# A change to a kernel

A Trainium2 kernel in raw Bass. Each change is traced through the code before it is run; then its result is given, and at the end why.

## The inputs

From the reference program:

~~~python
kernel_name = 'mk_gnn_ffn_d2_gnn_r8_d1d545'
~~~

The reference program's inputs, by name, type and shape:

~~~text
x: float32 [1024, 512]
src: int32 [17408]
dst: int32 [17408]
L0_gnn_Wq: float32 [512, 512]
L0_gnn_bq: float32 [512]
L0_gnn_Wk: float32 [512, 512]
L0_gnn_bk: float32 [512]
L0_gnn_Wv: float32 [512, 512]
L0_gnn_bv: float32 [512]
L0_ffn_gate_w: float32 [512, 8]
L0_ffn_gate_b: float32 [8]
L0_ffn_w1: float32 [8, 512, 256]
L0_ffn_b1: float32 [8, 256]
L0_ffn_w2: float32 [8, 256, 512]
L0_ffn_b2: float32 [8, 512]
L1_gnn_W1: float32 [512, 1024]
L1_gnn_b1: float32 [1024]
L1_gnn_W2: float32 [1024, 512]
L1_gnn_b2: float32 [512]
L1_gnn_eps: float32 [1]
L1_ffn_Wq: float32 [512, 512]
L1_ffn_bq: float32 [512]
L1_ffn_Wk: float32 [512, 512]
L1_ffn_bk: float32 [512]
L1_ffn_Wv: float32 [512, 512]
L1_ffn_bv: float32 [512]
L1_ffn_Wo: float32 [512, 512]
L1_ffn_bo: float32 [512]
L1_ffn_g1: float32 [512]
L1_ffn_beta1: float32 [512]
L1_ffn_g2: float32 [512]
L1_ffn_beta2: float32 [512]
L1_ffn_Wg: float32 [512, 8]
L1_ffn_bg: float32 [8]
L1_ffn_W1: float32 [8, 512, 256]
L1_ffn_b1: float32 [8, 256]
L1_ffn_W2: float32 [8, 256, 512]
L1_ffn_b2: float32 [8, 512]
~~~

## The kernel

This version passes the check below. Parts that the changes do not touch are left out, as marked.

~~~python
import concourse.bass as bass
from concourse import mybir
F32 = mybir.dt.float32
F32R = mybir.dt.float32r
F16 = mybir.dt.float16
I32 = mybir.dt.int32
U32 = mybir.dt.uint32
ALU = mybir.AluOpType
ACT = mybir.ActivationFunctionType
X_AXIS = mybir.AxisListType.X
Copy, Identity = ACT.Copy, ACT.Identity
P = 128
def ds(i, n=1):
    return bass.ds(i, n)
def build(nc, a, out, ctx):
    N, D = a["x"].shape
    NE = a["src"].shape[0]
    NT, KT = N // P, D // P
    HALF = N // 2
    EC = NE // P
    NEXP, _, HID = a["L0_ffn_w1"].shape
    HB = HID // P
    GB = a["L1_gnn_W1"].shape[1] // P
# ... lines 24 to 30 stand in the diff
    EDGE_BLOCKS = EC + NT
    COUNT_GROUPS = EDGE_BLOCKS // 4
    STEPS_OF = EDGE_BLOCKS + 1
    RING = 8
# ... lines 35 to 37 left out
    def const(name, shape, dt):
        size = 2 if dt == F16 else 4
        for s in shape[1:]:
            size *= s
        t = nc.alloc_sbuf_tensor_at(name, shape, dt, offset=place[0])
        place[0] += (size + 31) // 32 * 32
        return t
    ident = const("ident", [P, P], F32)
# ... lines 46 to 48 left out
    stats = const("stats", [P, NT, 6], F32)
# ... lines 50 to 66 left out
    gates = const("gates", [P, NT, NEXP], F32)
    gtmp = const("gtmp", [P, NT, NEXP], F32)
# ... lines 69 to 91 left out
    edges128 = const("edges128", [P, BLOCKS[0] + 1], F32)
    token1 = const("token1", [P, 2, NT], F32)
    spare1 = const("spare1", [P, BLOCKS[0]], F32)
    blocks_of, block_end, block_start = (const(n, [P, NEXP], F32) for n in ("blocks_of", "block_end", "block_start"))
    expert_f = const("expert_f", [P, BLOCKS[0]], F32)
    expert_i = const("expert_i", [P, BLOCKS[0]], I32)
    gather_i = const("gather_i", [P, BLOCKS[0]], U32)
    scatter_i = const("scatter_i", [P, BLOCKS[0]], U32)
# ... lines 100 to 107 stand in the diff
    raw_offset = place[0]
    RAW = const("RAW", [P, 4, D], F32)
    wh_offset = place[0]
    WH = const("WH", [P, 8, D], F32R)
    wl_offset = place[0]
    WL = const("WL", [P, 8, D], F32R)
    X = const("X", [P, NT, D], F32)
# ... lines 115 to 118 left out
    def arena(name, shape, dt, kb):
        return nc.alloc_sbuf_tensor_at(name, shape, dt, offset=A0 + int(kb * K))
# ... lines 121 to 153 left out
    XN = arena("XN", [P, NT, D], F32, 32)
# ... lines 155 to 157 left out
    W2R = arena("W2R", [P, NEXP, HB, D], F32, 80)
    W2L = arena("W2L", [P, NEXP, HB, D], F32R, 80)
    W2H = nc.alloc_sbuf_tensor_at("W2H", [P, NEXP, HB, D], F32R, offset=wh_offset)
    B1 = nc.alloc_sbuf_tensor_at("B1", [P, NEXP, HID], F32, offset=raw_offset)
# ... lines 162 to 167 stand in the diff
    BHH = arena("BHH", [P, 2, HB, P], F32R, 128)
    BHL = arena("BHL", [P, 2, HB, P], F32R, 130)
    BY = arena("BY", [P, 2, D], F32, 132)
    YT = arena("YT", [P, 2, NT, D], F32, 0)
    cmp4 = arena("cmp4", [P, 2, NT, NEXP, NEXP], F32, 128)
    lane_of = arena("lane_of", [P, 2 * NT, P], F16, 132)
    column_of = arena("column_of", [P, 2 * NT, BLOCKS[0]], F16, 118)
    reached = arena("reached", [P, 2 * NT, BLOCKS[0] + 1], F32, 119)
    inside = arena("inside", [P, 2 * NT, BLOCKS[0]], F32, 120.5)
    position = arena("position", [P, NT, NEXP], F32, 122)
    over = arena("over", [P, NEXP, NEXP], F32, 122.5)
    past = arena("past", [P, BLOCKS[0], NEXP], F32, 123)
    XNH = arena("XNH", [P, NT, D], F32R, 48)
    XNL = arena("XNL", [P, NT, D], F32R, 64)
# ... lines 182 to 196 left out
    VF = nc.alloc_sbuf_tensor_at("VF", [P, 2, HALF], F32, offset=wl_offset + 4 * D * 4)
    WO = [(WH[:, 3, :], WL[:, 3, :]), (WL[:, 6, :], WL[:, 7, :])]
    rows1 = nc.alloc_sbuf_tensor_at("rows1", [P, 2, D], F32, offset=raw_offset)
    assert A0 + 136 * K <= nc.sbuf_usable_end, (A0, nc.sbuf_usable_end)
    PS = nc.alloc_psum_tensor("PS", [P, 8, 512], F32)
    def banks(b, n=2):
# ... lines 203 to 209 stand in the diff
    def sem(name):
        return nc.alloc_semaphore(name)
    x_in, edges_in, cols0_in, cols_in = [sem(f"x_in{h}") for h in range(2)], sem("edges_in"), sem("cols0_in"), sem("cols_in")
    row0_in, rows1_in = sem("row0_in"), sem("rows1_in")
    setup, tabled = sem("setup"), sem("tabled")
    sort_dve, sort_ps = sem("sort_dve"), sem("sort_ps")
    edges_laned, edges_stepped, edges_moved = sem("edges_laned"), sem("edges_stepped"), sem("edges_moved")
    rows_ready, columns_ready, columns_used = sem("rows_ready"), sem("columns_ready"), sem("columns_used")
    act_columned, distanced = sem("act_columned"), sem("distanced")
    counted_act, counted_dve = sem("counted_act"), sem("counted_dve")
    raw_in = [sem(f"raw_in{s}") for s in range(4)]
    w_hi, w_ready = sem("w_hi"), sem("w_ready")
    gw_hi, gw_ready = sem("gw_hi"), sem("gw_ready")
    def stage_semaphores(stage, names, **rings):
        one = {n: sem(f"{stage}_{n}") for n in names.split()}
        more = {n: [sem(f"{stage}_{n}{i}") for i in range(k)] for n, k in rings.items()}
        return {**one, **more}
    LN = stage_semaphores("norm", "dve var root xn")
    TR = stage_semaphores("xt", "ps hi done")
    Q0 = stage_semaphores("qkv0", "ps hi v_ps v_hi v_done s_ps s_done bias", lo=2)
# ... lines 230 to 236 stand in the diff
        return 6 * which + order.index(what) + 1
    G = stage_semaphores("gnn", "hi lo diag chi clo ps rt_hi rt_lo h_ps mh y_ps featsum relu ml yfree", c_in=2)
    B = stage_semaphores("att1", "bq scaled q_ps q_hi q_lo k_ps k_hi k_lo v_ps v_f vt_ps v_hi v_lo s_ps mx exp rden norm "
                         "cx_hi cx_lo y_ps yfree x_saved", q_twice=2, t_ps=2, t_hi=2, t_lo=2, pv_ps=2)
    F = stage_semaphores("fin", "scaled n1 beta done out")
    wq = {0: a["L0_gnn_Wq"], 1: a["L1_ffn_Wq"]}
    wk = {0: a["L0_gnn_Wk"], 1: a["L1_ffn_Wk"]}
    def colblock(w, n):
        return w.rearrange("(k p) n -> p k n", p=P)[:, :, ds(n * P, P)]
# ... lines 246 to 261 left out
    def _(sp):
        def wait(s, value):
            sp.wait_ge(s, value)
            if not isinstance(value, int):
                sp.nop(nofuse=True)
        def load(u, dst_ap, src_ap, s, j):
            if j is None or j >= 4:
                wait(w_ready, u - 3)
            sp.dma_start(dst_ap, src_ap).then_inc(raw_in[s], 16)
        pt = "(p c) -> p c"
        sp.dma_start(src_i[:, :], a["src"].rearrange(pt, p=P)).then_inc(edges_in, 16)
        sp.dma_start(dst_i[:, :], a["dst"].rearrange(pt, p=P)).then_inc(edges_in, 16)
        for h in range(2):
            sp.dma_start(X[:, 4 * h:4 * h + 4, :],
                         a["x"][h * HALF:(h + 1) * HALF, :].rearrange("(t p) d -> p t d", p=P)).then_inc(x_in[h], 16)
        with nc.allow_non_contiguous_dma(reason="biases, one feature per partition"):
            sp.dma_start(bq0[:, :], a["L0_gnn_bq"].rearrange("(k p) -> p k", p=P)).then_inc(cols0_in, 16)
# ... lines 279 to 284 stand in the diff
            load(8 + k, RAW[:, k, :], a["L0_gnn_Wv"][k * P:(k + 1) * P, :], k, 8 + k)
        sp.dma_start(row0[:, :], a["L0_gnn_bv"].partition_broadcast(P)).then_inc(row0_in, 16)
        with nc.allow_non_contiguous_dma(reason="biases, one feature per partition"):
            for t, n in ((gb1, "L1_gnn_b1"), (bq1, "L1_ffn_bq"), (bk1, "L1_ffn_bk"), (bv1, "L1_ffn_bv")):
                sp.dma_start(t[:, :], a[n].rearrange("(k p) -> p k", p=P)).then_inc(cols_in, 16)
            for m, n in enumerate(("L0_ffn_gate_w", "L1_ffn_Wg")):
                sp.dma_start(gw[:, m, :, :], a[n].rearrange("(k p) e -> p k e", p=P)).then_inc(cols_in, 16)
        for m, n in enumerate(("L0_ffn_gate_b", "L1_ffn_bg")):
            sp.dma_start(gbias[:, m, :], a[n].partition_broadcast(P)).then_inc(cols_in, 16)
        sp.dma_start(eps1[:, 0:1], a["L1_gnn_eps"].partition_broadcast(P)).then_inc(cols_in, 16)
        wait(w_ready, U_GNN)
        def expert_biases(n):
            sp.dma_start(B1[:, :, :].rearrange("p e h -> p (e h)"),
                         a[n].rearrange("e h -> (e h)").partition_broadcast(P)).then_inc(M["b1_in"], 16)
        def load_w1(w1):
            for e in range(NEXP):
                sp.dma_start(W1R[:, e, :, :], w1[e].rearrange("(k p) h -> p k h", p=P)).then_inc(M["w_in"][e // 4], 16)
        def load_w2(which, w2, first, last):
            for half, w2_share in enumerate((96, 32)):
                wait(M["w_in"][half], which * (64 + w2_share) + 64)
# ... lines 305 to 311 stand in the diff
        def results(which):
            total = sum(BLOCKS[:which + 1])
# ... lines 314 to 322 stand in the diff
            sp.dma_start(counts_d[t * P:(t + 1) * P, :], CT[:, t, :]).then_inc(A["stored"], 16)
        expert_biases("L0_ffn_b1")
        for m, n in enumerate(("L0_ffn_b2", "L1_ffn_b2")):
            sp.dma_start(b2[:, m, :], a[n]).then_inc(cols_in, 16)
        wait(A["m1"], NT)
        load_w1(a["L0_ffn_w1"])
        wait(A["av_ps"], NT)
        load_w2(0, a["L0_ffn_w2"], 0, 6)
# ... lines 331 to 341 stand in the diff
            for par in range(2):
                wait(G["clo"], 2 * i + par + 1)
                gcount_in(2 * i + par + 2, par)
        wait(M["h_b1"], BLOCKS[0])
        with sp.Fori(0, 2) as g:
            for n in range(4):
                load(U_GNN + 8 * g + n, raw3(n), colblock(a["L1_gnn_W1"], 4 * g + n), n, None)
            for n in range(4):
                load(U_GNN + 8 * g + 4 + n, RAW[:, n, :], a["L1_gnn_W2"][ds((4 * g + n) * P, P), :], n, None)
        wait(G["featsum"], 2)
        sp.dma_start(row0[:, :], a["L1_ffn_bo"].partition_broadcast(P)).then_inc(row0_in, 16)
# ... lines 353 to 358 left out
        def queries_twice(hp, half):
            wait(B["q_lo"], 4 * hp + 2 * half + 2)
            q = slice(half * HALF, (half + 1) * HALF)
            for t in (AQH, AQL):
                sp.dma_start(f(t[DH:P, 0, q]), f(t[0:DH, 0, q])).then_inc(B["q_twice"][half], 16)
                sp.dma_start(f(t[0:DH, 1, q]), f(t[DH:P, 1, q])).then_inc(B["q_twice"][half], 16)
# ... lines 365 to 367 left out
        sp.dma_start(x_d[:, :], X[:, :, :].rearrange("p t d -> p (t d)")).then_inc(B["x_saved"], 16)
# ... lines 369 to 382 left out
        sp.dma_start(X[:, :, :].rearrange("p t d -> p (t d)"), x_d[:, :]).then_inc(B["x_saved"], 16)
        wait(B["y_ps"], NT * KT)
        wait(w_ready, U_END)
        for j, n in enumerate(("L1_ffn_g1", "L1_ffn_beta1")):
            sp.dma_start(rows1[:, j, :], a[n].partition_broadcast(P)).then_inc(rows1_in, 16)
        wait(B["bq"], 4)
        sp.dma_start(row0[:, :], a["L1_ffn_beta2"].partition_broadcast(P)).then_inc(row0_in, 16)
# ... lines 390 to 396 left out
        wait(M["acc"], 2 * NT)
        sp.dma_start(g2_row[:, :], a["L1_ffn_g2"].partition_broadcast(P)).then_inc(rows1_in, 16)
        for t in range(NT):
            wait(F["done"], t + 1)
            sp.dma_start(out[t * P:(t + 1) * P, :], X[:, t, :]).then_inc(F["out"], 16)
        wait(F["out"], 16 * NT)
    @block.gpsimd
    def _(gp):
        def wait(s, value):
            gp.wait_ge(s, value)
            if not isinstance(value, int):
                gp.nop(nofuse=True)
        gp.memset(ident[:, :], 0.0).then_inc(setup, 1)
        gp.memset(lower[:, :, :], 1.0).then_inc(setup, 1)
        gp.memset(before16[:, :], 0.0).then_inc(setup, 1)
        gp.memset(ones16[:, :], 1.0).then_inc(setup, 1)
        gp.iota(edges128[:, :], pattern=[[P, BLOCKS[0] + 1]], base=0, channel_multiplier=0,
                allow_small_or_imprecise_dtypes=True).then_inc(setup, 1)
        gp.iota(blocks16[:, :], pattern=[[1, STEPS_OF]], base=0, channel_multiplier=0,
                allow_small_or_imprecise_dtypes=True).then_inc(setup, 1)
        gp.iota(lanes1[:, :], pattern=[[1, P]], base=1, channel_multiplier=0,
                allow_small_or_imprecise_dtypes=True).then_inc(setup, 1)
        gp.iota(columns16[:, :], pattern=[[1, N]], base=0, channel_multiplier=0,
# ... lines 420 to 426 stand in the diff
                         base=0, pattern=[[-1, P]], channel_multiplier=1).then_inc(setup, 1)
        gp.affine_select(out=lower[:, :, :], in_=lower[:, :, :], compare_op=ALU.is_gt, fill=0.0,
                         base=0, pattern=[[1, NEXP], [-1, NEXP]], channel_multiplier=0).then_inc(setup, 1)
# ... lines 430 to 438 stand in the diff
            if scaled is not None:
                gp.tensor_scalar(RAW[:, raw, :], RAW[:, raw, :], DH ** -0.5, None, ALU.mult).then_inc(B["scaled"], 1)
                wait(B["scaled"], scaled + 1)
            wh = WH[:, slot, :] if wh is None else wh
            wl = WL[:, slot, :] if wl is None else wl
            gp.tensor_copy(wh, RAW[:, raw, :]).then_inc(w_hi, 1)
            wait(w_hi, u + 1)
            gp.tensor_tensor(wl, RAW[:, raw, :], f(wh), ALU.subtract).then_inc(w_ready, 1)
        def expert_lo(which):
            for e in range(POOL_LO[which]):
                wait(M["w_hi"], 2 * NEXP * which + e + 1)
                gp.tensor_tensor(W1L[:, e, :, :], W1R[:, e, :, :], f(W1H[:, e, :, :]), ALU.subtract).then_inc(M["w_lo"], 1)
# ... lines 451 to 464 stand in the diff
                if b + 5 < n:
# ... lines 466 to 474 stand in the diff
            wait(G["h_ps"], 4 * g)
            for n in range(4):
                split(U_GNN + 8 * g + n, U_GNN // 4 + 2 * g, n, n)
            wait(G["y_ps"], NT * g)
            for n in range(4):
                split(U_GNN + 8 * g + 4 + n, U_GNN // 4 + 2 * g + 1, n, 4 + n)
        wait(G["y_ps"], 2 * NT)
        def att_split(hp, j):
# ... lines 483 to 488 left out
            elif hp >= 2:
                wait(B["y_ps"], NT * (hp - 1))
# ... lines 491 to 495 left out
        def normalise(i):
            wait(B["rden"], i + 1)
            gp.tensor_scalar(AP_[:, i % 4, :], AP_[:, i % 4, :], rden[:, i % 4:i % 4 + 1], None,
                             ALU.mult).then_inc(B["norm"], 1)
# ... lines 500 to 517 left out
    def _(act):
        def wait(s, value):
            act.wait_ge(s, value)
            if not isinstance(value, int):
                act.nop(nofuse=True)
        def copy(dst, src, s, **kw):
            act.activation(dst, src, Copy, **kw).then_inc(s, 1)
        def root(turn):
            act.wait_ge(LN["var"], turn + 1)
            act.activation(rstd[:, :], ve[:, :], ACT.Sqrt).then_inc(LN["root"], 1)
# ... lines 528 to 548 left out
                got = act.activation(edge_steps[:, q % 2, j, 0:STEPS_OF], blocks16[:, :], ACT.Sign,
                                     bias=edge_step[:, 4 * q + j:4 * q + j + 1])
            got.then_inc(edges_stepped, 1)
        for i in range(2 * KT):
# ... lines 553 to 558 stand in the diff
            if i:
                steps()
            steps()
        for t in range(NT):
            act.wait_ge(Q0["v_ps"], t + 1)
            copy(VH[:, t, :], PS[:, t % 4, :], Q0["v_hi"])
            steps()
            steps()
        for t in range(NT):
            act.wait_ge(Q0["s_ps"], t + 1)
            copy(SR[:, t, :], banks((4, 0)[t % 2]), Q0["s_done"], scale=-D ** -0.5)
# ... lines 570 to 579 left out
        def column(i):
# ... lines 581 to 583 left out
            act.activation(act_columns[:, i % 4, :], distance[:, i % 2, :], ACT.Relu, bias=1.0, scale=-1.0).then_inc(act_columned, 1)
# ... lines 585 to 597 left out
        def no_edge(half, par):
# ... lines 599 to 602 left out
            act.activation(PEN[:, par, :], CT[:, t, :], ACT.Relu, bias=neg_col[:, 0:1], scale=-NEG).then_inc(A["penalty"], 1)
# ... lines 604 to 629 left out
        def moe(turn, which):
            def w1_hi(e):
                act.wait_ge(M["w_in"][e // 4], which * (160, 96)[e // 4] + 64)
                copy(W1H[:, e, :, :], W1R[:, e, :, :], M["w_hi"])
            def w2_hi(e):
                act.wait_ge(M["w_in"][e // 6], (which + 1) * (160, 96)[e // 6])
# ... lines 636 to 652 left out
            else:
                act.wait_ge(B["y_ps"], NT * KT)
# ... lines 655 to 659 left out
            if which == 0:
                act.wait_ge(M["gate_dve"], 4)
                act.activation(gtmp[:, :, :], gtmp[:, :, :], ACT.Exp).then_inc(M["g_exp"], 1)
# ... lines 663 to 666 left out
            first, n = which * BLOCKS[0], BLOCKS[which]
            def rows_hi(b):
# ... lines 669 to 671 left out
                act.wait_ge(M["x_ps"], g + 1)
                copy(BTH[:, g % 2, :, :], PS[:, g % 2, :].rearrange("p (k n) -> p k n", k=KT), M["x_hi"])
            def gelu(b):
                g = first + b
                act.wait_ge(M["h_b1"], g + 1)
                act.activation(BH[:, g % 2, :], BH[:, g % 2, :], ACT.Gelu).then_inc(M["gelu"], 1)
            def hidden_hi(b):
                g = first + b
                if g >= 2:
                    act.wait_ge(M["y_ps"], g - 1)
                act.wait_ge(M["t_ps"], g + 1)
                copy(BHH[:, g % 2, :, :], PS[:, 4 + g % 2, 0:HID].rearrange("p (k n) -> p k n", k=HB), M["t_hi"])
            def out_rows(b):
                g = first + b
# ... lines 686 to 692 stand in the diff
            for b in range(n):
                hidden_hi(b)
                if b + 2 < n:
# ... lines 696 to 702 left out
            copy(gatesT[0:NEXP, :], PS[0:NEXP, 4:6, :].rearrange("p a b -> p (a b)"), M["gt"])
# ... lines 704 to 712 left out
        for t in range(NT):
            act.wait_ge(LN["xn"], NT * 2 + t + 1)
# ... lines 715 to 720 left out
        for g in range(2):
            for n in range(4):
# ... lines 723 to 725 left out
                act.activation(MF[:, n % 2, :], banks(2 * (n % 2)), ACT.Relu,
                               bias=gb1[:, ds(4 * g + n)]).then_inc(G["relu"], 1)
# ... lines 728 to 764 left out
        def context_hi(g):
            hp, c, h = g // 4, (g // 2) % 2, g % 2
            act.wait_ge(B["pv_ps"][1], g + 1)
            if hp:
                act.wait_ge(B["y_ps"], NT * (hp - 1) + 4 * c + 4)
# ... lines 770 to 803 left out
    def _(v):
        def lo(dst, src, hi, s):
            v.tensor_tensor(dst, src, f(hi), ALU.subtract).then_inc(s, 1)
        def lo_biased(dst, src, bias, hi, s):
            v.scalar_tensor_tensor(out=dst, in0=src, scalar=bias, in1=f(hi), op0=ALU.add, op1=ALU.subtract).then_inc(s, 1)
        def norm_stats(turn, t, x):
            seen = turn * (2 * NT + 4) + 2 * t
            v.bn_stats(stats[:, t, :], x).then_inc(LN["dve"], 1)
            v.wait_ge(LN["dve"], seen + 1)
            v.bn_aggr(mv[:, t, :], stats[:, t, :]).then_inc(LN["dve"], 1)
        def norm_root(turn):
            done = turn * (2 * NT + 4) + 2 * NT
            v.wait_ge(LN["dve"], done)
            v.tensor_scalar(ve[:, :], mv[:, :, 1], 1e-5, None, ALU.add).then_inc(LN["var"], 1)
            v.wait_ge(LN["root"], turn + 1)
            v.reciprocal(inv[:, :], rstd[:, :]).then_inc(LN["dve"], 1)
            v.wait_ge(LN["dve"], done + 1)
            v.scalar_tensor_tensor(out=sq[:, :], in0=inv[:, :], scalar=-0.5, in1=inv[:, :],
                                   op0=ALU.mult, op1=ALU.mult).then_inc(LN["dve"], 1)
            v.wait_ge(LN["dve"], done + 2)
            v.tensor_tensor(ve[:, :], sq[:, :], ve[:, :], ALU.mult).then_inc(LN["dve"], 1)
            v.wait_ge(LN["dve"], done + 3)
            v.scalar_tensor_tensor(out=rstd[:, :], in0=ve[:, :], scalar=1.5, in1=inv[:, :],
                                   op0=ALU.add, op1=ALU.mult).then_inc(LN["dve"], 1)
            v.wait_ge(LN["dve"], done + 4)
        def normalise_rows(turn, src, dst):
            norm_root(turn)
            for t in range(NT):
                v.tensor_scalar(dst[:, t, :], src[:, t, :], mv[:, t, 0:1], rstd[:, t:t + 1],
                                ALU.subtract, ALU.mult).then_inc(LN["xn"], 1)
        def transposed(turn, th=XTH, tl=XTL):
            for t in range(NT):
                v.wait_ge(TR["hi"], NT * turn + t + 1)
                lo(tl[:, :, t * P:(t + 1) * P], PS[:, t % 4, :].rearrange("p (k n) -> p k n", k=KT),
                   th[:, :, t * P:(t + 1) * P], TR["done"])
        sorts = [0]
        def sort(ins):
            ins.then_inc(sort_dve, 1)
# ... lines 842 to 848 stand in the diff
        sort(v.tensor_tensor(in_tile[:, :, :], tile_f[:, :].unsqueeze(1).to_broadcast(per_tile),
                             blocks16[:, 0:NT].unsqueeze(2).to_broadcast(per_tile), ALU.is_equal))
        in_flat = in_tile[:, :, :].rearrange("p t c -> p (t c)")
# ... lines 852 to 854 left out
        v.tensor_tensor(tile_count16[:, :], seen[:, :, EC - 1], seen_before[:, :, 0], ALU.subtract).then_inc(sort_dve, 1)
# ... lines 856 to 933 left out
        v.tensor_tensor(X[:, :, :], X[:, :, :], row0[:, :].unsqueeze(1).to_broadcast([P, NT, D]), ALU.add).then_inc(Q0["bias"], 1)
# ... lines 935 to 950 left out
        def mask(half, par):
# ... lines 952 to 956 left out
            v.scalar_tensor_tensor(out=SM[:, par, :], in0=CT[:, t, :], scalar=1.0, in1=SR[:, t, :],
                                   op0=ALU.min, op1=ALU.mult).then_inc(A["m1"], 1)
# ... lines 959 to 962 left out
        def p_lo(half, par):
            t = 2 * half + par
            if t >= 2:
                v.wait_ge(A["done"], t - 1)
# ... lines 967 to 970 left out
        def residual(half, par):
# ... lines 972 to 975 left out
            v.scalar_tensor_tensor(out=x, in0=PS[:, par, :], scalar=rden[:, par:par + 1], in1=x,
                                   op0=ALU.mult, op1=ALU.add).then_inc(A["done"], 1)
            v.wait_ge(A["done"], t + 1)
# ... lines 979 to 992 left out
        def moe(turn, which, acc):
# ... lines 994 to 1008 left out
            def own(ins):
                ins.then_inc(M["gate_dve"], 1)
                steps[0] += 1
# ... lines 1012 to 1017 left out
            def wide(t):
                return t.unsqueeze(2).to_broadcast([P, NT, NEXP])
# ... lines 1020 to 1042 left out
            K_, nb, first = CHOICES[which], BLOCKS[which], which * BLOCKS[0]
# ... lines 1044 to 1047 left out
            v.tensor_scalar(mine8, gates[:, :, :], float(K_), None, ALU.is_lt).then_inc(M["routed"], 1)
            if which == 0:
                v.scalar_tensor_tensor(out=gates[:, :, :], in0=gates[:, :, :], scalar=2.0, in1=gtmp[:, :, :],
                                       op0=ALU.is_lt, op1=ALU.mult).then_inc(M["gates"], 1)
            else:
                v.tensor_scalar(gates[:, :, :], gates[:, :, :], 1.0, None, ALU.is_lt).then_inc(M["gates"], 1)
            def step(ins):
                own(ins)
                v.wait_ge(M["gate_dve"], steps[0])
# ... lines 1057 to 1076 left out
            step(v.tensor_tensor(inside[:, 0:KN, 0:nb], reached[:, 0:KN, 0:nb], reached[:, 0:KN, 1:nb + 1], ALU.subtract))
            own(v.scalar_tensor_tensor(out=lane[:, 0:KN], in0=column[:, 0:KN], scalar=-float(P), in1=places,
                                       op0=ALU.mult, op1=ALU.add))
            step(v.tensor_tensor(column_of[:, 0:KN, 0:nb], inside[:, 0:KN, 0:nb],
                                 token1[:, 0:K_, :].rearrange("p k t -> p (k t)").unsqueeze(2).to_broadcast([P, KN, nb]), ALU.mult))
            for c in range(K_):
                r = slice(c * NT, (c + 1) * NT)
                v.tensor_tensor(lane_of[:, r, :], lane[:, r].unsqueeze(2).to_broadcast([P, NT, P]),
                                lanes16[:, :].unsqueeze(1).to_broadcast([P, NT, P]), ALU.is_equal).then_inc(M["routed"], 1)
            step(v.scalar_tensor_tensor(out=past[:, 0:nb, :], in0=block_end[:, :].unsqueeze(1).to_broadcast([P, nb, NEXP]),
                                        scalar=float(P), in1=edges128[:, 0:nb].unsqueeze(2).to_broadcast([P, nb, NEXP]),
                                        op0=ALU.mult, op1=ALU.is_le))
            step(v.tensor_reduce(out=expert_f[:, 0:nb], in_=past[:, 0:nb, :], axis=X_AXIS, op=ALU.add))
            v.tensor_scalar(expert_i[:, 0:nb], expert_f[:, 0:nb], NEXP - 1.0, None, ALU.min).then_inc(M["routed"], 1)
            weights_lo(1)
            v.wait_ge(M["route_ps"], 2 * which + 2)
# ... lines 1093 to 1105 stand in the diff
            weights_lo(len(tasks))
            def rows_lo(b):
                g = first + b
                v.wait_ge(M["x_hi"], g + 1)
                lo(BTL[:, g % 2, :, :], PS[:, g % 2, :].rearrange("p (k n) -> p k n", k=KT), BTH[:, g % 2, :, :], M["x_lo"])
# ... lines 1111 to 1116 stand in the diff
                v.tensor_tensor(BH[:, g % 2, :], PS[:, 2 + g % 2, 0:HID], B1[:, ds(e), :].rearrange("p a n -> p (a n)"),
                                ALU.add).then_inc(M["h_b1"], 1)
            def hidden_lo(b):
                g = first + b
# ... lines 1121 to 1123 left out
            v.wait_ge(M["routed"], routed(which, "experts"))
            if which == 1:
                v.wait_ge(row0_in, 64)
                v.wait_ge(B["x_saved"], 32)
            rows_lo(0)
# ... lines 1129 to 1138 stand in the diff
                    rows_lo(b + 2)
                if b + 1 < nb:
# ... lines 1141 to 1183 stand in the diff
        def diagonal(t):
            v.wait_ge(G["c_in"][t % 2], 16 * (t // 2) + 16)
            c = CG[:, t % 2, t * P:(t + 1) * P]
            v.scalar_tensor_tensor(out=c, in0=ident[:, :], scalar=eps1[:, 1:2], in1=c,
                                   op0=ALU.mult, op1=ALU.add).then_inc(G["diag"], 1)
# ... lines 1189 to 1192 left out
        normalise_rows(1, X, XN)
        moe(1, 0, X)
        norm_root(2)
        def rows_lo(t):
            v.wait_ge(G["hi"], t + 1)
            lo(XNL[:, t, :], XN[:, t, :], XNH[:, t, :], G["lo"])
        for t in range(NT):
            v.tensor_scalar(XN[:, t, :], X[:, t, :], mv[:, t, 0:1], rstd[:, t:t + 1],
                            ALU.subtract, ALU.mult).then_inc(LN["xn"], 1)
# ... lines 1202 to 1212 left out
        v.tensor_tensor(XN[:, :, :], XN[:, :, :], row0[:, :].unsqueeze(1).to_broadcast([P, NT, D]), ALU.add).then_inc(G["featsum"], 1)
        v.wait_ge(G["featsum"], 2)
        v.tensor_tensor(X[:, :, :], X[:, :, :], XN[:, :, :], ALU.add).then_inc(G["featsum"], 1)
# ... lines 1216 to 1219 left out
        for g in range(2):
# ... lines 1221 to 1223 left out
            for t in range(NT):
                v.wait_ge(G["y_ps"], NT * g + t + 1)
# ... lines 1226 to 1230 left out
        v.tensor_scalar(bq1s[:, :], bq1[:, :], DH ** -0.5, None, ALU.mult).then_inc(B["bq"], 1)
# ... lines 1232 to 1235 left out
        v.tensor_tensor(XN[:, :, :], XN[:, :, :], row0[:, :].unsqueeze(1).to_broadcast([P, NT, D]), ALU.add).then_inc(B["bq"], 1)
# ... lines 1237 to 1273 left out
        def output(hp, t, bank=7):
            v.wait_ge(B["y_ps"], NT * hp + t + 1)
            v.tensor_tensor(XN[:, t, :], XN[:, t, :], PS[:, bank, :], ALU.add).then_inc(B["yfree"], 1)
# ... lines 1277 to 1314 left out
        def scaled_rows(turn, g_row, before, add, b_done, dst):
            norm_root(turn)
            for t in range(NT):
                v.scalar_tensor_tensor(out=XN[:, t, :], in0=XN[:, t, :], scalar=mv[:, t, 0:1], in1=g_row,
                                       op0=ALU.subtract, op1=ALU.mult).then_inc(F["scaled"], 1)
                if t:
                    v.wait_ge(F["scaled"], before + t)
                    v.scalar_tensor_tensor(out=dst[:, t - 1, :], in0=XN[:, t - 1, :], scalar=rstd[:, t - 1:t], in1=add(t - 1),
                                           op0=ALU.mult, op1=ALU.add).then_inc(b_done, 1)
            v.wait_ge(F["scaled"], before + NT)
            v.scalar_tensor_tensor(out=dst[:, NT - 1, :], in0=XN[:, NT - 1, :], scalar=rstd[:, NT - 1:NT], in1=add(NT - 1),
                                   op0=ALU.mult, op1=ALU.add).then_inc(b_done, 1)
        v.wait_ge(rows1_in, 32)
        scaled_rows(4, rows1[:, 0, :], 0, lambda t: rows1[:, 1, :], F["n1"], XN)
        moe(3, 1, XN)
        v.wait_ge(F["beta"], NT)
        v.wait_ge(rows1_in, 48)
        scaled_rows(5, g2_row[:, :], NT, lambda t: X[:, t, :], F["done"], X)
    @block.tensor
    def _(pe):
        def transposes(turn, src, ready, before):
            for t in range(NT):
                pe.wait_ge(ready, before + t + 1)
                if t >= 4:
                    pe.wait_ge(TR["done"], NT * turn + t - 3)
                for k in range(KT):
                    got = pe.transpose(PS[:, t % 4, k * P:(k + 1) * P], src[:, t, k * P:(k + 1) * P], ident[:, :])
# ... lines 1342 to 1348 stand in the diff
        moved = [0]
        def move_edges():
            q = moved[0]
# ... lines 1352 to 1361 left out
        transposes(0, XN0, LN["xn"], 0)
        pe.wait_ge(TR["done"], NT * 1)
# ... lines 1364 to 1438 left out
        def values(half, par):
            t = 2 * half + par
            pe.wait_ge(A["t_lo"], t + 1)
            if t >= 2:
                pe.wait_ge(A["done"], t - 1)
# ... lines 1444 to 1458 left out
        def moe(turn, which, ready, before):
# ... lines 1460 to 1462 left out
            for half in range(2):
                pe.wait_ge(TR["done"], NT * turn + 4 * half + 4)
# ... lines 1465 to 1479 left out
            pe.wait_ge(M["routed"], routed(which, "picked"))
# ... lines 1481 to 1488 left out
            K_, nb, first = CHOICES[which], BLOCKS[which], which * BLOCKS[0]
            lows = sum(2 * NEXP - n for n in POOL_LO[:which])
            for i in range(K_ * NT):
                if i % NT == 0:
                    pe.wait_ge(M["routed"], routed(which, f"lanes{i // NT}"))
                got = pe.matmul(PS[:, 3, 0:nb], lane_of[:, i, :], column_of[:, i, 0:nb], start=i == 0, stop=i == K_ * NT - 1)
            got.then_inc(M["route_ps"], 1)
            pe.wait_ge(M["routed"], routed(which, "experts"))
            held = [pe.alloc_register(f"expert{which}_{b}") for b in range(nb)]
            for b in range(0, nb, 12):
                pe.load(held[b:b + 12], expert_i[0:1, b:min(b + 12, nb)])
            experts = [pe.snap(r, min_val=0, max_val=NEXP - 1) for r in held]
# ... lines 1501 to 1509 stand in the diff
                if b == 0:
                    pe.wait_ge(M["w_lo"], sum(POOL_LO[:which + 1]))
                    pe.wait_ge(M["w_lo_dve"], lows + NEXP - POOL_LO[which])
                pe.wait_ge(M["x_lo"], g + 1)
                e = ds(experts[b])
# ... lines 1515 to 1520 left out
            def hidden_transposed(b):
                g = first + b
                pe.wait_ge(M["gelu"], g + 1)
                for k in range(HB):
                    got = pe.transpose(PS[:, 4 + g % 2, k * P:(k + 1) * P], BH[:, g % 2, k * P:(k + 1) * P], ident[:, :])
                got.then_inc(M["t_ps"], 1)
            def out_rows(b):
# ... lines 1528 to 1531 left out
                if g >= 2:
                    pe.wait_ge(M["y_sb"], g - 1)
# ... lines 1534 to 1539 left out
                got.then_inc(M["y_ps"], 1)
# ... lines 1541 to 1550 left out
            pe.wait_ge(M["gates"], which + 1)
# ... lines 1552 to 1555 left out
            pe.wait_ge(M["y_sb"], first + nb)
# ... lines 1557 to 1570 left out
        for g in range(2):
# ... lines 1572 to 1585 left out
            for t in range(NT):
# ... lines 1587 to 1591 left out
                got.then_inc(G["y_ps"], 1)
# ... lines 1593 to 1652 left out
        def output(hp, t, bank=7):
# ... lines 1654 to 1657 left out
            three_pass(pe, [PS[:, bank, :]], CXH[:, q], CXL[:, q], [WO[hp % 2][0]], [WO[hp % 2][1]],
                       True, True).then_inc(B["y_ps"], 1)
        for half in range(2):
            pe.wait_ge(TR["done"], NT * 2 + 4 * half + 4)
# ... lines 1662 to 1758 left out
~~~

## The check

Each version is built for the chip and then run in the instruction-level simulator with its race detector on. The run must end, and the outputs must be finite and agree with the reference within bounds. A version can fail by a data race, a semaphore race, a deadlock, NaN or inf, wrong values, a read of memory that it has not written, or a refusal by the build. The simulator fills memory that was never written with NaN and refuses most reads of bytes that still belong to an earlier tile.

## Change 1, to the kernel above

~~~diff
--- before.py
+++ after.py
@@ -24,7 +24,8 @@
     NH, DH = 8, D // 8
     NEG = 1000000.0
     CHOICES = (2, 1)
-    STEPS = (37, 22)
+    STEPS = (29, 22)
+    WIDE = D + NEXP
     POOL_LO = (3, 6)
     BLOCKS = tuple((k * N + NEXP * (P - 1)) // P for k in CHOICES)
     QUADS = EC // 4
@@ -100,8 +101,7 @@
     slot_f = const("slot_f", [P, 2, BLOCKS[0]], F32)
     place1 = const("place1", [P, 3, NT], F32)
     column, lane = (const(n, [P, 2 * NT], F32) for n in ("column", "lane"))
-    chosen = const("chosen", [P, NT, NEXP], F32)
-    gate_of = const("gate_of", [P, 2, NT], F32)
+    slot_gate = const("slot_gate", [P, 4], F32)
     neg_max = const("neg_max", [P, 4], F32)
     denom = const("denom", [P, 4], F32)
     rden = const("rden", [P, 4], F32)
@@ -162,6 +162,8 @@
     LTH = arena("LTH", [P, KT, N], F32R, 104)
     LTL = arena("LTL", [P, KT, N], F32R, 120)
     BX = arena("BX", [P, 3, D], F32, 112)
+    BXG = arena("BXG", [P, 6, WIDE], F32, 32)
+    YZ = arena("YZ", [P, D], F32, 64)
     BTH = arena("BTH", [P, 2, KT, P], F32R, 118)
     BTL = arena("BTL", [P, 2, KT, P], F32R, 122)
     BH = arena("BH", [P, 2, HID], F32, 126)
@@ -203,7 +205,8 @@
         return PS[:, b:b + n, :].rearrange("p a b -> p (a b)")
     counts_d = nc.dram_tensor("counts", (N, N), F32, kind="Internal").ap()
     xn_d = nc.dram_tensor("normalised", (N, D), F32, kind="Internal").ap()
-    y_d = nc.dram_tensor("expert_rows", (CHOICES[0] * N + BLOCKS[0] * P, D), F32, kind="Internal").ap()
+    xg_d = nc.dram_tensor("normalised_gates", (N, WIDE), F32, kind="Internal").ap()
+    y_d = nc.dram_tensor("expert_rows", (N + BLOCKS[0] * P, D), F32, kind="Internal").ap()
     x_d = nc.dram_tensor("x_saved", (P, NT * D), F32, kind="Internal").ap()
     def count_columns(k, j):
         return early_columns[:, k % RING, j, :] if k % RING < 2 else late_columns[:, k % RING - 2, j, :]
@@ -230,7 +233,8 @@
     A = stage_semaphores("att0", "penalty m1 m2 exp rden stored t_ps t_hi t_lo av_ps done")
     M = stage_semaphores("moe", "lg_ps gate_dve g_exp gates gt_ps gt g_ps acc routed route_ps w_hi w_lo b1_in "
                          "xn_saved added x_ps x_hi x_lo h_ps h_b1 gelu t_ps t_hi t_lo y_ps y_sb w_lo_dve",
-                         w_in=2, rows_in=3, rows_out=2, y_in=4)
+                         w_in=2, rows_in=6, rows_out=2, y_in=4)
+    y_clear, gates_saved = sem("y_clear"), sem("gates_saved")
     def routed(which, what):
         order = ("picked", "lanes0", "lanes1", "experts", "gather", "scatter")
         order = order if which == 0 else tuple(o for o in order if o != "lanes1")
@@ -279,6 +283,8 @@
             sp.dma_start(bk0[:, :], a["L0_gnn_bk"].rearrange("(k p) -> p k", p=P)).then_inc(cols0_in, 16)
         for u in range(4):
             load(u, raw3(u), colblock((wq, wk)[u % 2][0], u // 2), u, u)
+        wait(setup, 14)
+        sp.dma_start(y_d[0:N, :].rearrange("(t p) d -> p t d", p=P), YZ[:, :].unsqueeze(1).to_broadcast([P, NT, D])).then_inc(y_clear, 16)
         for u in range(4, 8):
             load(u, raw3(u % 4), colblock((wq, wk)[u % 2][0], u // 2), u % 4, u)
         for k in range(KT):
@@ -305,7 +311,8 @@
             for e in range(first, last):
                 sp.dma_start(W2R[:, e, :, :], w2[e].rearrange("(k p) n -> p k n", p=P)).then_inc(M["w_in"][e // 6], 16)
         def save_rows(which):
-            sp.dma_start(xn_d.rearrange("(t p) d -> p t d", p=P), XN[:, :, :]).then_inc(M["xn_saved"], 16)
+            rows = xg_d[:, 0:D] if which == 0 else xn_d
+            sp.dma_start(rows.rearrange("(t p) d -> p t d", p=P), XN[:, :, :]).then_inc(M["xn_saved"], 16)
             wait(M["lg_ps"], 2 * which + 2)
         def gcount_in(t, par):
             sp.dma_start(CG[:, par, :], counts_d[ds(t * P, P), :]).then_inc(G["c_in"][par], 16)
@@ -314,9 +321,8 @@
             for r in range(2):
                 wait(M["rows_out"][r], 16 * ((total + 1 - r) // 2))
             for g in range(4):
-                for c in range(CHOICES[which]):
-                    sp.dma_start(YT[:, c, 2 * g:2 * g + 2, :],
-                                 y_d[c * N + 2 * g * P:c * N + (2 * g + 2) * P, :].rearrange("(t p) d -> p t d", p=P)).then_inc(M["y_in"][g], 16)
+                sp.dma_start(YT[:, 0, 2 * g:2 * g + 2, :],
+                             y_d[2 * g * P:(2 * g + 2) * P, :].rearrange("(t p) d -> p t d", p=P)).then_inc(M["y_in"][g], 16)
         wait(columns_used, 2 * COUNT_GROUPS)
         for t in range(NT):
             wait((counted_act, counted_dve)[t % 2], NT // 2 + t // 2 + 1)
@@ -331,11 +337,13 @@
         wait(LN["xn"], 2 * NT)
         save_rows(0)
         load_w2(0, a["L0_ffn_w2"], 6, NEXP)
+        wait(M["gates"], 1)
+        with nc.allow_non_contiguous_dma(reason="eight gates behind each row"):
+            sp.dma_start(xg_d[:, D:WIDE].rearrange("(t p) e -> p t e", p=P), gates[:, :, :]).then_inc(gates_saved, 16)
         wait(A["stored"], 16 * NT)
-        wait(M["y_ps"], BLOCKS[0])
+        results(0)
         gcount_in(0, 0)
         gcount_in(1, 1)
-        results(0)
         wait(Q0["bias"], 1)
         sp.dma_start(row0[:, :], a["L1_gnn_b2"].partition_broadcast(P)).then_inc(row0_in, 16)
         with sp.Fori(0, NT // 2 - 1) as i:
@@ -420,7 +428,8 @@
                 allow_small_or_imprecise_dtypes=True).then_inc(setup, 1)
         gp.memset(seen_in[:, 0:1], 0.0).then_inc(setup, 1)
         gp.memset(neg_col[:, :], NEG).then_inc(setup, 1)
-        wait(setup, 10)
+        gp.memset(YZ[:, :], 0.0).then_inc(setup, 1)
+        wait(setup, 11)
         gp.affine_select(out=ident[:, :], in_=ident[:, :], compare_op=ALU.not_equal, fill=1.0,
                          base=0, pattern=[[-1, P]], channel_multiplier=1).then_inc(setup, 1)
         gp.affine_select(out=before16[:, :], in_=before16[:, :], compare_op=ALU.is_ge, fill=1.0,
@@ -430,9 +439,9 @@
         gp.memset(picked[:, :], 0.0).then_inc(tabled, 1)
         gp.iota(lanes16[:, :], pattern=[[1, P]], base=1 - P, channel_multiplier=0,
                 allow_small_or_imprecise_dtypes=True).then_inc(tabled, 1)
-        gp.iota(token1[:, :, :], pattern=[[N, 2], [P, NT]], base=1, channel_multiplier=1,
+        gp.iota(token1[:, :, :], pattern=[[0, 2], [P, NT]], base=1, channel_multiplier=1,
                 allow_small_or_imprecise_dtypes=True).then_inc(tabled, 1)
-        gp.iota(spare1[:, :], pattern=[[P, BLOCKS[0]]], base=2 * N + 1, channel_multiplier=1,
+        gp.iota(spare1[:, :], pattern=[[P, BLOCKS[0]]], base=N + 1, channel_multiplier=1,
                 allow_small_or_imprecise_dtypes=True).then_inc(tabled, 1)
         def split(u, turn, raw, slot, scaled=None, wh=None, wl=None):
             wait(raw_in[raw], 16 * (turn + 1))
@@ -451,14 +460,22 @@
         def expert_rows(which):
             first, n = which * BLOCKS[0], BLOCKS[which]
             def gather(b):
-                g = first + b
-                if g >= 3:
-                    wait(M["x_ps"], g - 2)
-                gp.indirect_dma_start(
-                    out=BX[:, g % 3, :], out_offset=None, in_=xn_d[:, :],
-                    in_offset=bass.IndirectOffsetOnAxis(ap=gather_i[:, b:b + 1], axis=0)).then_inc(M["rows_in"][g % 3], 16)
+                at = bass.IndirectOffsetOnAxis(ap=gather_i[:, b:b + 1], axis=0)
+                if which == 0:
+                    if b >= 6:
+                        wait(M["h_b1"], b - 5)
+                    gp.indirect_dma_start(out=BXG[:, b % 6, :], out_offset=None, in_=xg_d[:, :],
+                                          in_offset=at).then_inc(M["rows_in"][b % 6], 16)
+                    return
+                if b >= 3:
+                    wait(M["x_ps"], first + b - 2)
+                gp.indirect_dma_start(out=BX[:, b % 3, :], out_offset=None, in_=xn_d[:, :],
+                                      in_offset=at).then_inc(M["rows_in"][b % 3], 16)
             wait(M["routed"], routed(which, "scatter"))
             wait(M["xn_saved"], 16 * which + 16)
+            if which == 0:
+                wait(gates_saved, 16)
+                wait(y_clear, 16)
             for b in range(5):
                 gather(b)
             for b in range(n):
@@ -466,9 +483,15 @@
                     gather(b + 5)
                 g = first + b
                 wait(M["y_sb"], g + 1)
-                gp.indirect_dma_start(
-                    out=y_d[:, :], out_offset=bass.IndirectOffsetOnAxis(ap=scatter_i[:, b:b + 1], axis=0),
-                    in_=BY[:, g % 2, :], in_offset=None).then_inc(M["rows_out"][g % 2], 16)
+                to = bass.IndirectOffsetOnAxis(ap=scatter_i[:, b:b + 1], axis=0)
+                if which == 0:
+                    if b:
+                        wait(M["rows_out"][(b - 1) % 2], 16 * ((b - 1) // 2) + 16)
+                    gp.indirect_dma_start(out=y_d[:, :], out_offset=to, in_=BY[:, g % 2, :], in_offset=None,
+                                          compute_op=ALU.add).then_inc(M["rows_out"][g % 2], 16)
+                else:
+                    gp.indirect_dma_start(out=y_d[:, :], out_offset=to, in_=BY[:, g % 2, :],
+                                          in_offset=None).then_inc(M["rows_out"][g % 2], 16)
         expert_lo(0)
         expert_rows(0)
         with gp.Fori(0, 2) as g:
@@ -553,6 +576,8 @@
             n, j = i // 2, i % 4
             dst, bias = ((QH, bq0), (KH, bk0))[i % 2]
             act.wait_ge(Q0["ps"], i + 1)
+            if i == 1:
+                act.wait_ge(y_clear, 16)
             act.activation(dst[:, n, :], banks(2 * (i % 2)), Identity, bias=bias[:, n:n + 1]).then_inc(Q0["hi"], 1)
             act.wait_ge(raw_in[j], 16 * (i // 4) + 32)
             copy(WH[:, i, :], RAW[:, j, :], w_hi)
@@ -686,7 +711,11 @@
                 if g >= 2:
                     act.wait_ge(M["rows_out"][g % 2], 16 * (g // 2))
                 act.wait_ge(M["y_ps"], g + 1)
-                copy(BY[:, g % 2, :], PS[:, 6 + g % 2, :], M["y_sb"])
+                if which == 0:
+                    act.wait_ge(M["h_b1"], g + 1)
+                    copy(BY[:, g % 2, :], PS[:, 6 + g % 2, :], M["y_sb"], scale=slot_gate[:, b % 4:b % 4 + 1])
+                else:
+                    copy(BY[:, g % 2, :], PS[:, 6 + g % 2, :], M["y_sb"])
             rows_hi(0)
             rows_hi(1)
             gelu(0)
@@ -842,7 +871,7 @@
             sorts[0] += 1
             v.wait_ge(sort_dve, sorts[0])
         v.wait_ge(edges_in, 32)
-        v.wait_ge(setup, 13)
+        v.wait_ge(setup, 14)
         per_tile = [P, NT, EC]
         sort(v.tensor_scalar(tile_of[:, :], src_i[:, :], 7, None, ALU.logical_shift_right))
         sort(v.tensor_copy(tile_f[:, :], tile_of[:, :]))
@@ -1093,13 +1122,7 @@
             slot = PS[:, 3, 0:nb]
             own(v.scalar_tensor_tensor(out=slot_f[:, 0, 0:nb], in0=slot, scalar=0.0, in1=spare1[:, 0:nb],
                                        op0=ALU.is_equal, op1=ALU.mult))
-            if which == 0:
-                own(v.tensor_scalar(slot_f[:, 1, 0:nb], slot, float(N), float(N), ALU.is_gt, ALU.mult))
-                v.wait_ge(M["routed"], routed(which, "experts"))
-                step(v.tensor_scalar(expert_f[:, 0:nb], slot, -1.0, 0.0, ALU.add, ALU.max))
-                v.tensor_tensor(gather_i[:, 0:nb], expert_f[:, 0:nb], slot_f[:, 1, 0:nb], ALU.subtract).then_inc(M["routed"], 1)
-            else:
-                v.tensor_scalar(gather_i[:, 0:nb], slot, -1.0, 0.0, ALU.add, ALU.max).then_inc(M["routed"], 1)
+            v.tensor_scalar(gather_i[:, 0:nb], slot, -1.0, 0.0, ALU.add, ALU.max).then_inc(M["routed"], 1)
             v.wait_ge(M["gate_dve"], steps[0])
             v.scalar_tensor_tensor(out=scatter_i[:, 0:nb], in0=slot, scalar=-1.0, in1=slot_f[:, 0, 0:nb],
                                    op0=ALU.add, op1=ALU.add).then_inc(M["routed"], 1)
@@ -1111,6 +1134,10 @@
             def hidden_bias(b):
                 g = first + b
                 e = v.value_load(expert_i[0:1, b:b + 1], min_val=0, max_val=NEXP - 1)
+                if which == 0:
+                    if b >= 4:
+                        v.wait_ge(M["y_sb"], b - 3)
+                    v.tensor_copy(slot_gate[:, b % 4:b % 4 + 1], BXG[:, b % 6, D:WIDE][:, ds(e)])
                 if g >= 2:
                     v.wait_ge(M["t_ps"], g - 1)
                 v.wait_ge(M["h_ps"], g + 1)
@@ -1129,10 +1156,6 @@
             rows_lo(1)
             hidden_bias(0)
             v.wait_ge(M["gates"], which + 1)
-            def gate_of_choice(c):
-                step(v.tensor_tensor(chosen[:, :, :], gtmp[:, :, :], wide(place1[:, c, :]), ALU.is_equal))
-                step(v.tensor_tensor(chosen[:, :, :], chosen[:, :, :], gates[:, :, :], ALU.mult))
-                step(v.tensor_reduce(out=gate_of[:, c, :], in_=chosen[:, :, :], axis=X_AXIS, op=ALU.add))
             for b in range(nb):
                 hidden_lo(b)
                 if b + 2 < nb:
@@ -1141,43 +1164,29 @@
                     hidden_bias(b + 1)
                 if which == 1 and 2 <= b < 2 + NT:
                     v.tensor_tensor(X[:, b - 2, :], X[:, b - 2, :], row0[:, :], ALU.add).then_inc(F["beta"], 1)
-                if which == 0 and 2 <= b < 4:
-                    gate_of_choice(b - 2)
             assert steps[0] == STEPS[0] + which * STEPS[1], steps
             v.wait_ge(M["xn_saved"], 16 * which + 16)
             for t in range(NT):
                 v.wait_ge(M["g_ps"], which * NT + t + 1)
                 v.tensor_tensor(acc[:, t, :], acc[:, t, :], PS[:, (4 + t) % 8, :], ALU.add).then_inc(M["acc"], 1)
             v.wait_ge(M["acc"], which * NT + NT)
-            if which == 0:
-                diagonal(0)
-                diagonal(1)
-            added, stats_before = [2 * NT * which], (2, 5)[which] * (2 * NT + 4)
-            done = {}
-            def add_choice(t, c):
-                if c:
-                    v.wait_ge(M["added"], done[t, c - 1])
-                else:
-                    v.wait_ge(M["y_in"][t // 2], 16 * (CHOICES[0] * which + K_))
-                if which == 0:
-                    got = v.scalar_tensor_tensor(out=acc[:, t, :], in0=YT[:, c, t, :], scalar=gate_of[:, c, t:t + 1],
-                                                 in1=acc[:, t, :], op0=ALU.mult, op1=ALU.add)
-                else:
-                    got = v.tensor_tensor(acc[:, t, :], acc[:, t, :], YT[:, 0, t, :], ALU.add)
-                got.then_inc(M["added"], 1)
-                added[0] += 1
-                done[t, c] = added[0]
-            for t in range(NT + K_ + 1):
-                for c in range(K_):
-                    if 0 <= t - c < NT:
-                        add_choice(t - c, c)
-                if 0 <= t - K_ < NT:
-                    v.wait_ge(M["added"], done[t - K_, K_ - 1])
-                    v.bn_stats(stats[:, t - K_, :], acc[:, t - K_, :]).then_inc(LN["dve"], 1)
-                if 0 <= t - K_ - 1 < NT:
-                    k = t - K_ - 1
-                    v.wait_ge(LN["dve"], stats_before + max(2 * k, 1))
+            stats_before = (2, 5)[which] * (2 * NT + 4)
+            def add_rows(t):
+                v.wait_ge(M["y_in"][t // 2], 16 * which + 16)
+                v.tensor_tensor(acc[:, t, :], acc[:, t, :], YT[:, 0, t, :], ALU.add).then_inc(M["added"], 1)
+            for t in range(NT + 2):
+                if t < NT:
+                    add_rows(t)
+                if 0 <= t - 1 < NT:
+                    v.wait_ge(M["added"], NT * which + t)
+                    v.bn_stats(stats[:, t - 1, :], acc[:, t - 1, :]).then_inc(LN["dve"], 1)
+                if t >= 2:
+                    k = t - 2
+                    v.wait_ge(LN["dve"], stats_before + max(2 * k + (k + 1 < NT), 1))
                     v.bn_aggr(mv[:, k, :], stats[:, k, :]).then_inc(LN["dve"], 1)
+                if which == 0 and t == NT:
+                    diagonal(0)
+                    diagonal(1)
         v.wait_ge(cols_in, 16 * 11)
         v.tensor_scalar(eps1[:, 1:2], eps1[:, 0:1], 1.0, None, ALU.add).then_inc(G["featsum"], 1)
         v.wait_ge(G["featsum"], 1)
@@ -1342,7 +1351,7 @@
                 got.then_inc(TR["ps"], 1)
         def two_banks(b):
             return [PS[:, b, :], PS[:, b + 1, :]]
-        pe.wait_ge(setup, 13)
+        pe.wait_ge(setup, 14)
         pe.wait_ge(sort_dve, SORTS[0])
         pe.matmul(PS[:, 6, 0:NT], before16[:, :], tile_count16[:, :], start=True, stop=True)
         pe.matmul(PS[:, 6, NT:2 * NT], ones16[:, :], tile_count16[:, :], start=True, stop=True).then_inc(sort_ps, 1)
@@ -1501,9 +1510,14 @@
             pe.wait_ge(M["routed"], routed(which, "scatter"))
             def rows_transposed(b):
                 g = first + b
-                pe.wait_ge(M["rows_in"][g % 3], 16 * (g // 3) + 16)
+                if which == 0:
+                    rows = BXG[:, b % 6, :]
+                    pe.wait_ge(M["rows_in"][b % 6], 16 * (b // 6) + 16)
+                else:
+                    rows = BX[:, b % 3, :]
+                    pe.wait_ge(M["rows_in"][b % 3], 16 * ((BLOCKS[0] + 5 - b % 3) // 6 + b // 3 + 1))
                 for k in range(KT):
-                    got = pe.transpose(PS[:, g % 2, k * P:(k + 1) * P], BX[:, g % 3, k * P:(k + 1) * P], ident[:, :])
+                    got = pe.transpose(PS[:, g % 2, k * P:(k + 1) * P], rows[:, k * P:(k + 1) * P], ident[:, :])
                 got.then_inc(M["x_ps"], 1)
             def hidden(b):
                 g = first + b
~~~

### Trace

1. The hunks in order:
 - `STEPS` goes from (37, 22) to (29, 22); `WIDE = D + NEXP` is added.
 - `chosen` and `gate_of` are removed; `slot_gate` [P,4] is added.
 - `BXG` (arena 32) and `YZ` (arena 64) are added.
 - DRAM `xg_d` [N, WIDE] is added. `y_d` shrinks to N + BLOCKS[0]·P rows.
 - `rows_in` grows from 3 to 6; `y_clear` and `gates_saved` are added.
 - SP clears `y_d[0:N]`, saves rows to `xg_d` and gates behind them, reads back one `YT` plane, and moves `results(0)` before the first `gcount_in` calls.
 - GpSimd memsets `YZ` and changes the `token1` pattern and the `spare1` base. Six slots serve the gather of layer 0, and its scatter uses `compute_op=ALU.add`.
 - ACT waits for `y_clear` at i = 1 and scales BY by `slot_gate`.
 - DVE simplifies `gather_i`, copies the slot gate, drops the gate steps, and rewrites the add/statistics loop.
 - PE changes the `setup` wait, the rows buffer and the `rows_in` waits.

2. Sizes. The printed shapes fit N = 1024, D = 512, NT = 8, KT = 4, NEXP = 8. `BLOCKS` is then 3064 // 128 = 23 and 2040 // 128 = 15. WIDE = 520. BXG takes 6·520·4 = 12480 bytes from 32K, inside XN's 32K to 48K. The constants shrink.

3. `setup` count. There were 10 increments before the affine selects. The YZ memset makes 11, and three selects make 14. SP, DVE and PE all wait for 14. Nothing in that GpSimd prefix waits on SP, so there is no cycle. SP starts the clear before any `load` that waits on `w_ready`, so ACT's `y_clear` wait at i = 1 ends. Which early buffers cover YZ at 64K is in lines left out.

4. Is XN dead when BXG is filled? Gather waits for `routed(..., "scatter")` and `xn_saved`. Routing follows the logits and hence the transposes of XN, and the save has landed. The next printed write of XN comes after `moe(1, 0, X)`, behind `y_in`, which follows every scatter and so every transpose of BXG. This closes.

5. Gather semaphores. In layer 0, b = 6 waits `h_b1 >= 1`, which is the end of hidden_bias(0), the last reader of slot 0; b = 22 waits 17, block 16, same slot 4. PE waits `rows_in[b % 6]` at 16·(b // 6) + 16: b = 22 gives 64, the fourth fill of slot 4. For layer 1 the base is (23 + 5 − r) // 6 = 4 for r = 0, 1, 2, and blocks r, r+6, r+12, r+18 number four. The printed wait reads `16 * ((BLOCKS[0] + 5 - b % 3) // 6 + b // 3 + 1)`: b = 0 gives 80, b = 14 gives 144, the ninth fill of semaphore 2. Correct.

6. Does the gate copy on DVE see a landed gather? `hidden_bias(b)` has no `rows_in` wait. `rows_lo(b)` precedes it, waits `x_hi`, which follows `x_ps`, which follows the full `rows_in` count. For b = 0 the order is rows_lo(0), rows_lo(1), hidden_bias(0). The gate columns come in the same DMA as the rows. `gates_saved` is waited for before the first gather, after `wait(M["gates"], 1)` on SP. Closed.

7. Reuse of `slot_gate`. Block 4 waits `y_sb >= 1`, the end of out_rows(0). ACT waits `h_b1 >= g + 1`. The copy has no increment of its own, but the bias add behind it has; the Trainium skill's PSUM page calls VectorE's queue strict FIFO. A per-partition scale is a legal ACTIVATE operand. ACT scales block b − 4 several blocks earlier than block b's gate is copied, so no cycle shows, though ACT's exact loop order is left out.

8. DVE step count. Two calls of three gate steps and two slot steps go: 37 − 8 = 29. The surviving `v.wait_ge(M["gate_dve"], steps[0])` still orders `slot_f` before `scatter_i`. The number of `routed` increments is unchanged.

9. Statistics loop. The order is s0, s1, a0, s2, a1, and so on, so s_k is increment 2k for k ≥ 1. a_0 waits 1, a_3 waits 7 with 8 issued, a_7 waits 14, which is s7. Sixteen in all, as before. `added` waits NT·which + t before bn_stats of t − 1. `y_in` gets 16 per layer per group and the wait is 16·which + 16. Closed.

10. Indices. `token1` now gives token + 1 for both choices, at most 1024, exact in fp16. An empty slot is 0. `gather_i` becomes max(slot − 1, 0). `scatter_i` is slot − 1, or for empty slots N + 128·b + p, at most 1024 + 2943 = 3967, below 3968 rows. In bounds. A block belongs to one expert, so real rows do not repeat inside one scatter, and spare rows are distinct.

11. Ordering of accumulating scatters. The Trainium skill's DMA page says an accumulate reads its destination and writes it later, and that the earlier DMA's semaphore must be awaited. Block b waits `rows_out[(b - 1) % 2]` at 16·((b − 1) // 2) + 16: b = 1 gives 16 on semaphore 0, b = 22 gives 176 on semaphore 1, its eleventh. Correct. `results(0)` waits 12·16 and 11·16, all scatters.

12. Who wrote the bytes that the accumulate reads? Rows 0 to N − 1: `sp.dma_start(y_d[0:N, :]...)`, awaited by `wait(y_clear, 16)`. Rows N and above: layer 0 has 23·128 = 2944 slots and 2048 chosen tokens, so 896 slots are empty on every input. Each goes to a spare row with `compute_op=ALU.add`. No printed line writes `y_d[N:]` before; `y_d` is an Internal DRAM tensor created with no contents. In the old version those rows were plain writes, so no read happened. Now the accumulate reads them, and the simulator holds NaN there.

13. Does that NaN reach an output? `results` reads only rows 0 to N − 1, and layer 1 writes its spare rows plainly. The output values stay clean. The fault is therefore the read itself, on every schedule, and the NaN sum written to spare rows.

14. Weighing. Semaphore counts, slot reuse and arithmetic close. The single remaining fault is the add onto spare rows of `y_d` that nothing initialised; it occurs in layer 0 at the first block with an empty slot. The check names a read of unwritten memory as a failure. Doubt remains because the poisoned rows are never consumed, so a simulator that does not examine an accumulating DMA's destination would let it go. The forecast is a refusal for reading unwritten memory.

Verdict before the run: it reads memory that it has not written, or goes out of bounds (chance of passing: 42 in 100).

### Result

The version passed the check. It also gave the right result on a Trainium2 chip.

## Why change 1 passed

A near version deadlocked:

~~~text
DeadlockException: Deadlock detected!
simulate(): machine quiescent with 32 timeline(s) still parked — deadlock:
  core 0 I-1265: parked on SemWait { wait: SyncWait { sync_type: semaphore, id: 198, ant_name: Some("y_clear"), wait_mode: sem_ge_imm, wait_value: Some(16), wait_reg: None }, receive_overhead_ns: 8 }
  core 0 I-221: parked on SemWait { wait: SyncWait { sync_type: semaphore, id: 126, ant_name: Some("w_ready"), wait_mode: sem_ge_imm, wait_value: Some(6), wait_reg: None }, receive_overhead_ns: 0 }
[cut]
~~~

From that version to this one:

~~~diff
--- before.py
+++ after.py
@@ -284,4 +284,6 @@
         for u in range(4):
             load(u, raw3(u), colblock((wq, wk)[u % 2][0], u // 2), u, u)
+        wait(setup, 14)
+        sp.dma_start(y_d[0:N, :].rearrange("(t p) d -> p t d", p=P), YZ[:, :].unsqueeze(1).to_broadcast([P, NT, D])).then_inc(y_clear, 16)
         for u in range(4, 8):
             load(u, raw3(u % 4), colblock((wq, wk)[u % 2][0], u // 2), u % 4, u)
@@ -297,6 +299,4 @@
             sp.dma_start(gbias[:, m, :], a[n].partition_broadcast(P)).then_inc(cols_in, 16)
         sp.dma_start(eps1[:, 0:1], a["L1_gnn_eps"].partition_broadcast(P)).then_inc(cols_in, 16)
-        wait(setup, 14)
-        sp.dma_start(y_d[0:N, :].rearrange("(t p) d -> p t d", p=P), YZ[:, :].unsqueeze(1).to_broadcast([P, NT, D])).then_inc(y_clear, 16)
         wait(w_ready, U_GNN)
         def expert_biases(n):
~~~

The easiest place to break is the clear of `y_d`. ACT does `act.wait_ge(y_clear, 16)` at `i == 1`, before it makes the next weight copy, so the SP queue must reach the clear without needing that copy.

The SP line `wait(setup, 14)` and the clear stand after loads 0 to 3, which wait on nothing. They precede `load(4, ...)`, the first to do `wait(w_ready, u - 3)`. The printed GpSimd setup prefix has no wait on SP, so `setup` reaches 14, the DMA lands and ACT goes on.

The near version issued the clear after the bias loads, behind `load(8 + k, ...)`. At i = 0 ACT copies the weight of load 4, which lets `w_ready` reach 5. At i = 1 it parks on `y_clear`, so the weight of load 5 is never copied. Load 9 waits for 9 − 3 = 6, and the clear lies behind it. The printed part of the message shows these two waits: `y_clear` at 16 and `w_ready` at 6. The deciding rule comes from the code: a queue issues its waits in order, so a signal must not stand behind a wait that needs work which its receiver does after waiting for that signal.

The accumulating scatters also hold: each waits for the previous block's `rows_out`, as the Trainium skill's DMA page requires. Their uninitialised spare rows are never read back by `results`.

The trace in hindsight. Step 12 found a true fact and step 14 made too much of it. `compute_op=ALU.add` does accumulate onto rows N and above of `y_d`, which no printed line writes. The trace assumed that this read would be refused, and step 12 stated as fact that the simulator holds NaN there. The run gave no refusal. Whether it skips the destination of an accumulating DMA or fills this DRAM tensor otherwise is not shown.

Step 13 already had the deciding line: `results` reads only `y_d[2 * g * P:(2 * g + 2) * P, :]`, up to row N − 1, and layer 1 overwrites its spare rows plainly. Its last sentences nevertheless called the read itself the fault, on every schedule, which the run did not bear out. The passing version therefore has the uninitialised accumulate, and it is harmless to the output.

Step 3 closed the real risk correctly but in one sentence. It did not run `w_ready` by hand, where load 9 needs 6 and ACT at i = 1 supplies it. The move of `diagonal` and of the first `gcount_in` calls got no step. The counts in steps 5, 8, 9 and 11 recount correctly.

To carry over. When a new DMA releases a wait on another engine, list every wait ahead of it on its issuing queue and check that none needs work which the released engine does after that wait. An accumulate onto uninitialised rows of a float32 Internal DRAM tensor that nothing reads back did not fail this check, so follow such rows to a consumer before ranking them as the fault.
